# A change to a kernel

A Trainium2 kernel in raw Bass. Each change is traced through the code before it is run; then its result is given, and at the end why.

## The inputs

The reference program's inputs, by name, type and shape:

~~~text
x: float32 [8192, 64]
adj: float32 [8192, 8192]
L0_gnn_W: float32 [2, 128, 64]
L1_gnn_weight: float32 [64, 64]
L1_gnn_bias: float32 [64]
L2_gnn_u: float32 [8192, 64]
L3_gnn_W: float32 [64, 128]
~~~

## The kernel

This version passes the check below. Parts that the changes do not touch are left out, as marked.

~~~python
import concourse.bass as bass
from concourse import mybir
from contextlib import ExitStack
N = 8192
F = 64
P = 128
BLOCK = 512
NB = N // BLOCK
TPB = BLOCK // P
SQUARE = 32
QUARTERS = P // SQUARE
SQUARES = BLOCK // SQUARE
HALF = BLOCK // 2
NT = N // P
SWEEPS = 5
GROUP = 4
NGROUPS = NT // GROUP
X_LOADS = ((0, 0, 4), (1, 4, 8), (3, 8, 16))
SLOT = TPB * BLOCK
SHARED = 5
RING = 8
SLOTS = SHARED + RING
TURN = (14, 15)
FILL_UP = {2: (6, 7, 8, 9, 10, 11, 12, 13), 4: (7, 8, 9, 10, 11, 12, 13)}
FILLS = {2: (1, 1, 3, 1, 1, 1), 4: (3, 1, 2, 1, 0, 0)}
FILL_DOWN = (1, 3, 4, 5, 6, 2, 7, 8, 9)
REUSED_WITHIN = 12
RETAINED = ((NB - 1, NB - 4), (NB - 1, NB - 3), (NB - 1, NB - 2), (NB - 1, NB - 1), (NB - 2, NB - 2))
FILL_LAST = tuple((NB - 1, j) for j in range(NB - 5, NB))
DEGREES_AT = {11: (12, 16), 7: (8, 12), 3: (4, 8), 0: (1, 4)}
DEGREES_LAST = (0, 1)
SHARE = 1.0
TOGETHER = 2
READY_AT = 4
SEVEN_SWEEPS = (2, 3)
SEVENS_OVER = 7
PLAIN_FIRST = 3
SEVENS_BEFORE_PLAIN = 2
PLAIN_END = {(3, NB - 1): 3}
SUMS = 2
COLUMNS = 14
EPS = 1e-5
P_DROP = 0.1
WITH_OWN_OPERAND = (1, 2, 5)
FIRST_CONSTS = 2
LATER_CONSTS = 6
CONSTS_AT = 3
class Row:
    def __init__(self, r):
        self.r = r
        self.sweep = r // NB + 1
        at = r % NB
        upwards = self.sweep in (2, 4, 5)
        self.i = i = NB - 1 - at if upwards else at
        self.half = (self.sweep - 1) % 2
        self.own = self.sweep in WITH_OWN_OPERAND
        self.single = {1: [*range(i + 1, NB), i], 3: [] if i else [i], 5: [*range(i, -1, -1)]}.get(self.sweep, [])
        self.double = {1: [*range(max(0, i - 2), i)], 2: [*range(NB - 1, i, -1)], 3: [*range(i)], 4: [*range(NB - 1, i, -1)]}\
            .get(self.sweep, [])
        self.sevens = []
        if self.sweep in SEVEN_SWEEPS and len(self.double) > SEVENS_OVER:
            first, end = PLAIN_FIRST, len(self.double) - PLAIN_END.get((self.sweep, i), 1)
            between = first + SEVENS_BEFORE_PLAIN
            self.sevens = [j for n, j in enumerate(self.double) if first <= n < end and n != between]
ROWS = [Row(r) for r in range(SWEEPS * NB)]
ROW_OF = {(row.sweep, row.i): row for row in ROWS}
class Block:
    def __init__(self, number, row, j, kind, first, last):
        self.number, self.row, self.j, self.kind, self.first, self.last = number, row, j, kind, first, last
        self.seven = kind == "double" and j in row.sevens
def make_plan():
    plan, count = [], [0]
    def extend(steps):
        for step in steps:
            if callable(step):
                step()
            else:
                plan.append(step)
    def blocks(row, js, kind, at=None):
        for n, j in enumerate(js):
            extend((at or {}).get(n, []))
            whole = {"single": row.single, "double": row.double}.get(kind, js)
            plan.append(("block", Block(count[0], row, j, kind, j == whole[0], j == whole[-1])))
            count[0] += 1
        extend((at or {}).get(len(js), []))
    def late(sweep, i, js, taken=True):
        blocks(ROW_OF[sweep, i], js, "late")
        taking = ("added", plan[-1][1])
        if taken:
            plan.append(taking)
        return taking
    def early(i, js):
        blocks(ROW_OF[1, i], js, "early")
        plan.append(("added_both", plan[-1][1]))
    def row_of(row, post_at, hoisted=False, between=None):
        n_single = 0 if hoisted else len(row.single)
        total = n_single + len(row.double)
        before = [("post", ROWS[row.r - 1])] if row.r % NB or row.sweep == SWEEPS else []
# ... lines 99 to 121 left out
    def upwards(sweep, between=None):
        bottom, before = ROW_OF[sweep, NB - 1], ROW_OF[sweep - 1, NB - 1]
        fill = [*FILL_UP[sweep]]
        fills = FILLS[sweep]
        def fill_with(n, taken=True):
            takings = []
            for _ in range(n):
                i = fill.pop()
                takings.append(late(sweep, i, [i], taken))
            return takings
# ... lines 132 to 168 left out
    def downwards(row):
        if row.sweep == 3 and row.i >= 1 and row.i - 1 not in FILL_UP[4] and row.i - 1 not in TURN:
            late(4, row.i - 1, [row.i - 1])
    for row in ROWS[:NB]:
# ... lines 173 to 215 left out
    for row in ROWS[2 * NB + 3: 3 * NB]:
# ... lines 217 to 221 left out
    def of_sweep_5(i, n):
        done = i + 1 if n >= READY_AT else i + 2
        def some():
            due[0] += 1 / SHARE
            ready = {k: [j for j in js if j >= done and (k, j) not in FILL_LAST] for k, js in open_blocks.items()}
            while due[0] >= TOGETHER and any(ready.values()):
                k = max(ready, key=lambda k: (min(len(ready[k]), TOGETHER), max([0, *ready[k]]), k))
                js = ready.pop(k)[:TOGETHER]
                due[0] -= len(js)
                open_blocks[k] = [j for j in open_blocks[k] if j not in js]
                late(SWEEPS, k, js)
        def own():
            known = [low for at, (low, _) in DEGREES_AT.items() if at > i or at == i and n > 2]
            if known and n in (3, 5, 7) and unturned and unturned[0].i >= max(done, min(known)):
                plan.append(("turn", unturned.pop(0)))
        return [some, own]
    upwards(4, of_sweep_5)
    unposted = [ROWS[4 * NB - 1]]
    for row in ROWS[4 * NB:]:
        row.single = open_blocks[row.i]
        steps = []
        if row.i == NB - 1 or row.i == NB - 2 or row.i % 2:
            steps = [("post", of) for of in unposted]
            unposted = []
        unposted.append(row)
        if len(row.single) == 1:
            blocks(row, row.single, "single")
            plan.append(("first", row))
            plan.extend(steps)
        else:
            blocks(row, row.single, "single", {1: steps})
            plan.append(("first", row))
        if row.i == 15:
            plan.append(("close_upper", row))
        if row.i == 14:
            plan.append(("degree", row))
        if row.i == 13:
            plan.extend(("scale", of) for of in unturned)
        if row.i == 9:
            plan.extend(("turn", of) for of in unturned)
        if row.i == 5:
            plan.extend(("turn_rest", of) for of in unturned)
    for row in unposted:
        plan.append(("post", row))
    return plan
def with_sevens(plan):
    every = [b for what, b in plan if what == "block" and b.seven]
    columns = {(b.row.sweep, b.j) for b in every}
    rows = [row for row in ROWS if row.sevens]
    steps, made = [], 0
    for what, of in plan:
        steps.append((what, of))
        if what == "post" and (of.sweep, of.i) in columns:
            steps.append(("combine", of))
        elif what == "block" and of.seven:
            n = every.index(of)
            of_row = [b for b in every if b.row is of.row]
            if of is of_row[-1]:
                steps.append(("mix", of.row))
            following = every[n + SUMS:n + SUMS + 1]
            if of is not of_row[-1] and following and following[0].row is of.row:
                steps.append(("sums7", following[0]))
        elif of in rows and what == ("post" if of.r % NB == NB - 1 else "doubles"):
            steps.append(("mixed", of))
    return with_first_sums(steps, every)
def with_first_sums(steps, every):
    rows = [row for row in ROWS if row.sevens]
    firsts = {row.r: [b for b in every if b.row is row][:SUMS] for row in rows}
    out = []
    for what, of in steps:
        out.append((what, of))
        if what == "mixed" and of.r + 1 in firsts:
            out.extend(("sums7", b) for b in firsts[of.r + 1])
        elif what == "block" and of.kind == "double" and of.first and of.row in rows and of.row.r - 1 not in firsts:
            out.extend(("sums7", b) for b in firsts[of.row.r])
    return out
def used(row, kind, plan):
    return next(b.number for what, b in plan if what == "block" and b.row is row and b.kind == kind and b.last) + 1
PLAN = with_sevens(make_plan())
BLOCKS = [block for what, block in PLAN if what == "block"]
ADDED = [last for what, last in PLAN if what in ("added", "added_both")]
LOWER_BLOCKS = [b for b in BLOCKS if b.row.sweep == 1 and b.kind != "late" and b.j <= b.row.i]
UPPER_BLOCKS = [b for b in BLOCKS if b.row.sweep == 4 and b.kind == "double"]
DEGREE_BLOCKS = LOWER_BLOCKS + UPPER_BLOCKS
LOWER_OF = {i: [b for b in LOWER_BLOCKS if b.row.i == i] for i in range(NB)}
UPPER_OF = {i: [b for b in UPPER_BLOCKS if b.row.i == i] for i in range(NB)}
PARTS = 2
DEGREE_GROUPS = [*DEGREES_AT.values(), DEGREES_LAST]
def folded_with(rows):
    order = [("lower", b.row.i) for b in LOWER_BLOCKS if b is LOWER_OF[b.row.i][-1]]
    order += [("upper", b.row.i) for b in UPPER_BLOCKS if b is UPPER_OF[b.row.i][-1]]
    return max(n + 1 for n, (_, i) in enumerate(order) if rows[0] <= i < rows[1])
def degree_group(row):
    if row.sweep == SWEEPS:
        return len(DEGREE_GROUPS) - 1
    return [*DEGREES_AT].index(row.i)
class Load:
    def __init__(self, first):
        self.uses, self.slot, self.turn = [first], None, None
def make_loads():
    loads, of, latest = [], [], {}
    for b in BLOCKS:
        at = b.row.i, b.j
        load = latest.get(at)
        near = load and b.number - load.uses[-1].number <= REUSED_WITHIN
        if load and not load.uses[0].seven and (near or b.row.sweep == SWEEPS and at in RETAINED):
            load.uses.append(b)
        else:
            load = latest[at] = Load(b)
            loads.append(load)
        of.append(load)
    return loads, of
def place_loads(loads):
    opened = max(b.number for b in BLOCKS if b.seven)
    free = {slot: -1 if slot >= SHARED else opened for slot in range(SLOTS)}
    turns = {slot: 0 for slot in range(SLOTS)}
    for load in loads:
        first = load.uses[0].number
        slot = min((slot for slot in free if free[slot] < first), key=lambda slot: (free[slot], slot))
        load.slot, load.turn = slot, turns[slot]
        turns[slot] += 1
        free[slot] = load.uses[-1].number
LOADS, LOAD_OF = make_loads()
place_loads(LOADS)
SEVEN_ROWS = [row for row in ROWS if row.sevens]
SEVEN_BLOCKS = [b for b in BLOCKS if b.seven]
COMBINED = [(row.sweep, row.i) for what, row in PLAN if what == "combine"]
def sums_place(sweep, j):
    return sorted({j for s, j in COMBINED if s == sweep}).index(j)
def rows_with_doubles(r):
    return sum(bool(row.double) for row in ROWS[: r + 1])
def rows_with_first(r):
    return sum(bool(row.single or not row.double) for row in ROWS[: r + 1])
def turned_by_tensor(row):
    return row.sweep == 2 and row.i == NB - 1
def closed_by_tensor(row):
    return row.sweep != 4 or row.i > NB - 4
def posts(r):
    return sum(closed_by_tensor(row) for row in ROWS[: r + 1])
def rows_turned_back(r):
    return sum(not closed_by_tensor(row) for row in ROWS[: r + 1])
def rows_with_own(r):
    return sum(turned_by_tensor(row) for row in ROWS[: r + 1])
def rows_in_squares(r):
    return sum(row.own and not turned_by_tensor(row) for row in ROWS[: r + 1])
def added_to(row):
    return max([n + 1 for n, last in enumerate(ADDED) if last.row is row], default=0)
SPARE = [("spare", 0), ("spare", 1)]
SINGLE = [("single_acc", 0), ("single_acc", 1)]
IDLE_FOR = 24
def make_places():
    singles = {bank: [] for bank in SINGLE}
    for n, (what, of) in enumerate(PLAN):
# ... lines 375 to 380 left out
    place_of, before, last, first = {}, {}, {}, None
    for n, (what, of) in enumerate(PLAN):
# ... lines 383 to 406 left out
        before[key] = [last[bank][1]] if bank in last else []
        last[bank] = (n, use)
    return place_of, before
PLACE_OF, USED_BEFORE = make_places()
def make_begun():
    begun, fresh, held_over, count = set(), set(), {}, 0
    for what, of in PLAN:
        if what in ("added", "added_both"):
# ... lines 415 to 426 left out
FRESH, HELD_OVER = make_begun()
def gnn_kernel(nc, adj, x, w_both, w_own, bias, u, identity, ones, out):
    f32 = mybir.dt.float32
    ALU = mybir.AluOpType
    ACT = mybir.ActivationFunctionType
    ctx = ExitStack()
    with ctx:
        def sb(name, shape):
            return ctx.enter_context(nc.sbuf_tensor(name, shape, f32))
        def bank(name):
            return ctx.enter_context(nc.psum_tensor(name, [P, BLOCK], f32))
        def sem(name):
            return ctx.enter_context(nc.semaphore(name))
# ... lines 440 to 443 left out
        sums, both = single_acc
        store = sb("store", [P, SLOTS * SLOT])
        operand = sb("operand", [P, NT, 2 * F])
        partial = sb("partial", [P, NB, BLOCK])
        resid = sb("resid", [P, NT, F])
        w_stack = sb("w_stack", [P, SWEEPS, F])
        bias_sb = sb("bias_sb", [P, F])
        ident = sb("ident", [P, P])
        fold_sb = sb("fold_sb", [P, P])
        lane = sb("lane", [P, SQUARE])
        stack = sb("stack", [P, 2, BLOCK])
        scaled = sb("scaled", [P, 2, TPB, F])
        deg_part = sb("deg_part", [P, 2 * BLOCK])
        deg_quarter = sb("deg_quarter", [P, PARTS, NB, SQUARES])
        deg_plus = sb("deg_plus", [P, NB, TPB])
        rdeg = sb("rdeg", [P, NT])
        keep = sb("keep", [P, TPB, F])
        for_layer = sb("for_layer", [P, 2, TPB, F])
        tanh_out = for_layer
        u_in = for_layer
        centred = sb("centred", [P, GROUP, F])
        by_node = sb("by_node", [P, TPB, F])
        stats = sb("stats", [P, 2, GROUP, 6])
        moments = sb("moments", [P, 2, GROUP, 2])
        sd = sb("sd", [P, 2, GROUP])
        rsd = sb("rsd", [P, GROUP])
        eps = sb("eps", [P, 1])
        banks = {"spare": spare, "single_acc": single_acc}
        def bank_of(key):
            name, n = PLACE_OF[key]
            return banks[name][n]
        mixing = scaled[:, :, :, :].rearrange("p s t f -> p (s t f)")
        def inside(at, *dims):
            base = store[:, at:at + 1]
            return bass.AP(base.tensor, base.offset, [base.ap[0], *([step, count] for step, count in dims), [1, HALF]])
        def sums_at(b):
            return SEVEN_BLOCKS.index(b) % SUMS * 3 * BLOCK
        def block_sums(b):
            at = sums_at(b)
            return inside(at, (BLOCK, 2)), inside(at + HALF, (BLOCK, 2)), inside(at + 2 * BLOCK, (HALF, 2))
        def operand_sums(sweep, j):
            at = SUMS * 3 * BLOCK + sums_place(sweep, j) * 4 * 2 * F
            return [store[:, at + n * 2 * F:at + (n + 1) * 2 * F].rearrange("p (t f) -> p t f", t=2) for n in range(4)]
        def below(i):
            return store[:, i * BLOCK:(i + 1) * BLOCK]
        loaded = [sem(f"loaded{i}") for i in range(SLOTS)]
        x_loaded = [sem(f"x_loaded{i}") for i in range(len(X_LOADS))]
        first_consts = sem("first_consts")
        later_consts = sem("later_consts")
# ... lines 493 to 526 left out
        first_product_saved = sem("first_product_saved")
        mix_done = sem("mix_done")
        sevens_taken = sem("sevens_taken")
        weights_cleared = sem("weights_cleared")
        def data_of(b):
            at = LOAD_OF[b.number].slot * SLOT
            return store[:, at:at + SLOT]
        def wait_loaded(wait_ge, b):
            load = LOAD_OF[b.number]
            wait_ge(loaded[load.slot], 16 * (load.turn + 1))
        def wait_saved(wait_ge, r):
            first = rows_with_doubles(min(r, NB - 1))
            if r < NB and first:
                wait_ge(partial_added, first)
            if r >= NB and rows_with_doubles(r) > first:
                wait_ge(partial_saved, rows_with_doubles(r) - first)
        def wait_partial(wait_ge, row):
            if row.sweep == 1:
                return
            before = ROW_OF[row.sweep - 1, row.i]
            if before.double:
                wait_saved(wait_ge, before.r)
            if before.sevens:
                wait_ge(sevens_taken, SEVEN_ROWS.index(before) + 1)
        def wait_operand(wait_ge, sweep, j):
            if sweep == 1:
                wait_ge(first_ready, j * TPB // GROUP + 1)
            elif sweep == 2:
                wait_ge(tanh_ready, ROW_OF[1, j].r + 1)
            else:
                wait_ge(norm_ready, ROW_OF[sweep - 1, j].r + 1 - NB)
        def tiles(i):
            return slice(i * TPB, (i + 1) * TPB)
        def half_of(half):
            return slice(half * F, (half + 1) * F)
        def nodes_of(half):
            return slice(half * HALF, (half + 1) * HALF)
        block = ctx.enter_context(nc.Block())
        @block.sync
        def _(sp):
            last_in = {}
            for n, load in enumerate(LOADS):
                b = load.uses[0]
                for piece, (at, first, end) in enumerate(X_LOADS):
                    if at == n:
                        cut = slice(first * GROUP, end * GROUP)
                        sp.dma_start(resid[:, cut, :], x[:, cut, :]).then_inc(x_loaded[piece], 16)
                old = last_in.get(load.slot)
                if old:
                    sp.wait_ge(blocks_used, old.uses[-1].number + 1)
                    for use in old.uses:
                        if use in DEGREE_BLOCKS:
                            sp.wait_ge(deg_added, DEGREE_BLOCKS.index(use) + 1)
                elif load.slot < SHARED:
                    sp.wait_ge(blocks_used, SEVEN_BLOCKS[-1].number + 1)
                last_in[load.slot] = load
                sp.dma_start(store[:, load.slot * SLOT:(load.slot + 1) * SLOT], adj[b.row.i, b.j])\
                    .then_inc(loaded[load.slot], 16)
        @block.gpsimd
        def _(pool):
            pool.memset(w_stack[:, 2:4, :], 0.0).then_inc(weights_cleared, 1)
            pool.memset(deg_quarter[:, 1:], 0.0).then_inc(deg_cleared, 1)
            for row in ROWS:
                if row.sweep == 3:
                    pool.wait_ge(norm_ready, row.r - 1 - NB)
                    pool.dma_start(u_in[:, row.r % 2], u[:, tiles(row.i), :]).then_inc(u_loaded[row.r % 2], 16)
        @block.tensor
        def _(pe):
            waited = {}
            def wait_new(semaphore, value):
                if waited.get(semaphore.name, 0) < value:
                    waited[semaphore.name] = value
                    pe.wait_ge(semaphore, value)
            def tiles_of(b):
                return data_of(b).rearrange("p (t i) -> p t i", t=TPB)
            def one_product(b, acc):
                stream = tiles_of(b)
                for t in range(TPB):
                    for h in range(2):
                        last = nc.tensor.matmul(
                            acc[half_of(h), 0:HALF], operand[:, b.j * TPB + t, half_of(b.row.half)],
                            stream[:, t, nodes_of(h)], start=b.first and t == 0, stop=b.last and t == TPB - 1)
                return last
            def single(b):
                if b.first:
                    wait_place(("single", b.row.r))
                return one_product(b, single_acc[b.row.r % 2])
            def wait_place(key):
                for what, of in USED_BEFORE[key]:
                    if what == "added":
                        wait_new(added_taken, ADDED.index(of) + 1)
                    elif what == "turn":
                        wait_new(own_ready, rows_with_own(of.r))
                    elif what == "single":
                        wait_new(first_taken, rows_with_first(of.r))
                    elif what == "seven":
                        wait_new(sevens_taken, SEVEN_ROWS.index(of) + 1)
                    else:
                        wait_new(deg_taken, degree_group(of) + 1)
            def two_products(b, acc):
                stream = tiles_of(b)
                for t in range(TPB):
                    for half in range(2):
                        last = nc.tensor.matmul(
                            acc[half_of(half), :], operand[:, b.j * TPB + t, half_of(half)], stream[:, t, :],
                            start=b.first and t == 0, stop=b.last and t == TPB - 1)
                return last
# ... lines 634 to 657 left out
            def double(b):
                if b.seven:
                    return seven_products(b)
                if b.first and rows_with_doubles(b.row.r - 2):
                    wait_new(sums_ready, rows_with_doubles(b.row.r - 2))
                    wait_saved(wait_new, b.row.r - 2)
                return two_products(b, double_acc[b.row.r % 2])
            group_bank = [None]
            def early_or_late(b):
                if b.first:
                    wait_place(b.number)
                    group_bank[0] = bank_of(b.number)
                return (two_products if b.kind == "early" else one_product)(b, group_bank[0])
            def turn(row):
                wait_new(later_consts, 16 * LATER_CONSTS)
                wait_operand(wait_new, row.sweep, row.i)
                wait_place(("turn", row.r))
                acc = bank_of(("turn", row.r))
                for k in range(2):
                    for h in range(2):
                        t = 2 * h + k
                        last = nc.tensor.matmul(acc[half_of(h), k * P:(k + 1) * P], operand[:, row.i * TPB + t, half_of(row.half)], ident[:, :], start=True, stop=True)
                last.then_inc(turned, 1)
# ... lines 681 to 714 left out
            def degrees(row):
                first, end = DEGREE_GROUPS[degree_group(row)]
                wait_new(fold_made, 1)
                wait_new(deg_cleared, 1)
                wait_new(deg_squared, folded_with((first, end)))
                wait_place(("degree", row.r))
                acc = bank_of(("degree", row.r))
                for part in range(PARTS):
                    last = nc.tensor.matmul(acc[:, 0:(end - first) * SQUARES], fold_sb[:, :],
                                            deg_quarter[:, part, first:end].rearrange("p i b -> p (i b)"), start=part == 0, stop=part == PARTS - 1)
                last.then_inc(deg_summed, 1)
            for what, of in PLAN:
                if what == "block":
                    wait_operand(wait_new, of.row.sweep, of.j)
                    if of.kind in ("double", "early"):
                        wait_operand(wait_new, of.row.sweep + 1, of.j)
                    wait_loaded(wait_new, of)
                    multiply = {"single": single, "double": double, "early": early_or_late, "late": early_or_late}
                    multiply[of.kind](of).then_inc(blocks_used, 1)
                elif what == "turn" and turned_by_tensor(of):
                    turn(of)
                elif what == "post" and closed_by_tensor(of):
                    post(of)
                elif what == "degree":
                    degrees(of)
        @block.scalar
        def _(act):
            deviations = [0]
            def deviation(n, slot):
                deviations[0] += 1
                act.wait_ge(var_ready, deviations[0])
                nc.scalar.activation(sd[:, slot, 0:n], moments[:, slot, 0:n, 1], ACT.Sqrt, bias=eps[:, 0:1]).then_inc(sd_ready, 1)
            def scale_own(row):
                wait_operand(act.wait_ge, row.sweep, row.i)
                act.wait_ge(deg_taken, 1 + next(n for n, (first, end) in enumerate(DEGREE_GROUPS) if first <= row.i < end))
                if row.r >= (SWEEPS - 1) * NB + 2:
                    act.wait_ge(squares_ready, rows_in_squares(row.r - 2))
                for t in range(TPB):
                    last = nc.scalar.activation(scaled[:, row.r % 2, t], operand[:, row.i * TPB + t, half_of(row.half)],
                                                ACT.Copy, scale=deg_plus[:, row.i, t:t + 1])
                last.then_inc(own_scaled, 1)
            act.wait_ge(eps_set, 1)
            for g in range(2):
                deviation(GROUP, g % 2)
            act.wait_ge(weights_cleared, 1)
            upper, lower = half_of(0), half_of(1)
            act.dma_start(w_stack[upper, 0, :], w_both[upper, 0, :]).then_inc(first_consts, 16)
            act.dma_start(w_stack[lower, 0, :], w_own[upper, 0, :]).then_inc(first_consts, 16)
            def load_constants():
                act.dma_start(w_stack[upper, 2:SWEEPS:2, :], w_both[upper, 2:SWEEPS:2, :]).then_inc(later_consts, 16)
                act.dma_start(w_stack[upper, 1, :], w_own[lower, 0, :]).then_inc(later_consts, 16)
                act.dma_start(w_stack[lower, 1:4:2, :], w_both[lower, 1:4:2, :]).then_inc(later_consts, 16)
                act.dma_start(w_stack[lower, 4, :], w_own[lower, 1, :]).then_inc(later_consts, 16)
                for to, of in ((bias_sb, bias), (ident, identity)):
                    act.dma_start(to[:], of[:]).then_inc(later_consts, 16)
            for g in range(2, NGROUPS):
                deviation(GROUP, g % 2)
            for what, row in PLAN:
                if what in ("block", "added", "added_both", "combine", "sums7", "mixed", "close_upper", "degree"):
                    continue
                slot = row.r % 2
                if what == "mix":
                    n = SEVEN_ROWS.index(row)
                    act.wait_ge(blocks_used, max(b.number for b in SEVEN_BLOCKS if b.row is row) + 1)
                    if n:
                        act.wait_ge(mix_done, n)
                    nc.scalar.copy(mixing[half_of(row.half), :], both[half_of(1 - row.half), :]).then_inc(first_product_saved, 1)
                elif what == "doubles" and row.sweep > 1:
                    act.wait_ge(blocks_used, used(row, "double", PLAN))
                    other = half_of(1 - row.half)
                    nc.scalar.copy(partial[other, row.i, :], double_acc[slot][other, :]).then_inc(partial_saved, 1)
                elif what == "scale" or what == "turn" and row.sweep == SWEEPS and row is not ROWS[-1]:
                    scale_own(row)
                elif what == "turn" and turned_by_tensor(row):
# ... lines 789 to 793 left out
                elif what == "post":
# ... lines 795 to 801 left out
                    if row.sweep in (2, 3, 4):
                        deviation(TPB, 0)
                    if row.sweep == SWEEPS:
                        if row is ROWS[-1]:
                            act.wait_ge(half_done, 1)
                            first = slice(row.i * TPB, row.i * TPB + TPB // 2)
# ... lines 808 to 814 left out
            for slot in range(2):
                act.wait_ge(out_stored[slot], 16 * (NB // 2 + slot))
        @block.vector
        def _(dve):
            steps = [0]
            def link(instruction):
                steps[0] += 1
                instruction.then_inc(step, 1)
                dve.wait_ge(step, steps[0])
            norms = [0]
            def variances(values, n, slot):
                for t in range(n):
                    last = nc.vector.bn_stats(stats[:, slot, t, :], values[:, t, :])
                link(last)
                for t in range(n):
                    last = nc.vector.bn_aggr(moments[:, slot, t, :], stats[:, slot, t, :])
                last.then_inc(var_ready, 1)
            def normalize(values, n, slot):
                norms[0] += 1
                dve.wait_ge(sd_ready, norms[0])
                link(nc.vector.reciprocal(rsd[:, 0:n], sd[:, slot, 0:n]))
                for t in range(n):
                    last = nc.vector.tensor_scalar(centred[:, t, :], values[:, t, :], moments[:, slot, t, 0:1],
                                                   rsd[:, t:t + 1], ALU.subtract, ALU.mult)
                link(last)
            def first_variances(g):
                dve.wait_ge(x_loaded[next(n for n, (_, _, end) in enumerate(X_LOADS) if g < end)], 16)
                variances(resid[:, g * GROUP:(g + 1) * GROUP, :], GROUP, g % 2)
            def first_operand(g):
                if g + 1 < NGROUPS:
                    first_variances(g + 1)
                cut = slice(g * GROUP, (g + 1) * GROUP)
                normalize(resid[:, cut, :], GROUP, g % 2)
                nc.vector.tensor_scalar_max(operand[:, cut, 0:F], centred[:, :, :], 0.0).then_inc(first_ready, 1)
            def make_folding():
                dve.wait_ge(later_consts, 16 * LATER_CONSTS)
                link(nc.vector.reduce_sum(lane[:, :], ident[:, :].rearrange("p (q r) -> p r q", q=QUARTERS),
                                          axis=mybir.AxisListType.X))
                nc.vector.tensor_copy(fold_sb[:, :].rearrange("p (q r) -> p q r", q=QUARTERS),
                                      lane[:, :].unsqueeze(1).to_broadcast([P, QUARTERS, SQUARE])).then_inc(fold_made, 1)
            folds = [0]
            def fold(part, i, sums):
                folds[0] += 1
                nc.vector.transpose(deg_part[:, BLOCK:], sums).then_inc(deg_turned, 1)
                dve.wait_ge(deg_turned, folds[0])
                if folds[0] == 1:
                    dve.wait_ge(deg_cleared, 1)
                nc.vector.reduce_sum(deg_quarter[:, part, i, :], deg_part[:, BLOCK:].rearrange("p (b c) -> p b c", c=SQUARE),
                                     axis=mybir.AxisListType.X).then_inc(deg_squared, 1)
                dve.wait_ge(deg_squared, folds[0])
            def add_lower(n, b):
                data, mine = data_of(b), LOWER_OF[b.row.i]
                wait_loaded(dve.wait_ge, b)
                nc.vector.tensor_tensor(deg_part[:, :], data[:, 0:2 * BLOCK], data[:, 2 * BLOCK:], ALU.add).then_inc(deg_added, 1)
                dve.wait_ge(deg_added, n + 1)
                to = below(b.row.i)
                if b is mine[0]:
                    link(nc.vector.tensor_tensor(to, deg_part[:, 0:BLOCK], deg_part[:, BLOCK:], ALU.add))
                else:
                    link(nc.vector.tensor_tensor(to, to, deg_part[:, 0:BLOCK], ALU.add))
                    link(nc.vector.tensor_tensor(to, to, deg_part[:, BLOCK:], ALU.add))
                if b is mine[-1]:
                    fold(0, b.row.i, to)
            def add_upper(n, b):
                acc, data, mine = deg_part[:, :], data_of(b), UPPER_OF[b.row.i]
                wait_loaded(dve.wait_ge, b)
                if b is mine[0]:
                    nc.vector.tensor_tensor(acc, data[:, 0:2 * BLOCK], data[:, 2 * BLOCK:], ALU.add).then_inc(deg_added, 1)
                else:
                    link(nc.vector.tensor_tensor(acc, acc, data[:, 0:2 * BLOCK], ALU.add))
                    nc.vector.tensor_tensor(acc, acc, data[:, 2 * BLOCK:], ALU.add).then_inc(deg_added, 1)
                dve.wait_ge(deg_added, n + 1)
                if b is mine[-1] and b.row.i:
                    close_upper(b.row.i)
            def close_upper(i):
                link(nc.vector.tensor_tensor(deg_part[:, 0:BLOCK], deg_part[:, 0:BLOCK], deg_part[:, BLOCK:], ALU.add))
                fold(1, i, deg_part[:, 0:BLOCK])
            def add_to(to, got, fresh):
                if fresh:
                    return nc.vector.tensor_copy(to, got)
                return nc.vector.tensor_tensor(to, got, to, ALU.add)
            def turn_in_squares(row, features=range(F // SQUARE)):
                if row.sweep == SWEEPS:
                    dve.wait_ge(own_scaled, row.r + 1 - (SWEEPS - 1) * NB)
                    before = ROW_OF[SWEEPS - 1, row.i]
                    dve.wait_ge(*((sums_ready, rows_with_doubles(before.r)) if before.double else (first_taken, rows_with_first(before.r))))
                    own, stacked = scaled[:, row.r % 2], partial[:, row.i, :]
                else:
                    if row.r >= 2:
# ... lines 904 to 914 left out
            def wait_stack(row):
                if closed_by_tensor(ROWS[row.r - 2]):
                    dve.wait_ge(posted, posts(row.r - 2))
                else:
                    dve.wait_ge(turned_back, rows_turned_back(row.r - 2))
            def turn_back(row):
                dve.wait_ge(sums_ready, rows_with_doubles(row.r))
                for c in range(F // SQUARE):
                    at = row.half * F + c * SQUARE
                    sums = stack[at:at + SQUARE, row.r % 2, :].rearrange("p (t n) -> p t n", t=TPB)
                    for q in range(QUARTERS):
                        part = slice(q * SQUARE, (q + 1) * SQUARE)
                        last = nc.vector.transpose(by_node[part, :, c * SQUARE:(c + 1) * SQUARE], sums[:, :, part])
                last.then_inc(turned_back, 1)
                dve.wait_ge(turned_back, rows_turned_back(row.r))
            def take_first(row):
                if row.double and not row.single:
                    return
                if 2 <= row.r < (SWEEPS - 1) * NB:
                    wait_stack(row)
                part = half_of(row.half)
                stacked = partial[part, row.i, :] if row.sweep == SWEEPS else stack[part, row.r % 2, :]
                if row.single:
                    dve.wait_ge(blocks_used, used(row, "single", PLAN))
# ... lines 939 to 953 left out
                last.then_inc(first_taken, 1)
            def combine(row):
                sweep, j = row.sweep, row.i
                if sweep != SEVEN_SWEEPS[0]:
# ... lines 958 to 982 left out
            def mix(row):
# ... lines 984 to 987 left out
                if added_to(row):
                    dve.wait_ge(added_taken, added_to(row))
                dve.wait_ge(blocks_used, max(b.number for b in SEVEN_BLOCKS if b.row is row) + 1)
                stacked = stack[mine, row.r % 2, :]
                nc.vector.tensor_tensor(stacked, sums[mine, :], partial[mine, row.i, :], ALU.add)
# ... lines 993 to 996 left out
                by_halves = stacked.rearrange("p (h i) -> p h i", h=2)
                nc.vector.tensor_tensor(by_halves, by_halves, common.unsqueeze(1).to_broadcast([F, 2, HALF]), ALU.add).then_inc(mix_done, 1)
            def mixed(row):
                n = SEVEN_ROWS.index(row)
                mine, other = half_of(row.half), half_of(1 - row.half)
                wait_saved(dve.wait_ge, row.r)
                dve.wait_ge(mix_done, n + 1)
                part = partial[other, row.i, :]
                by_halves = part.rearrange("p (h i) -> p h i", h=2)
                second = part[:, nodes_of(1)]
                link(nc.vector.tensor_tensor(part, sums[other, :], part, ALU.add))
                link(nc.vector.tensor_tensor(by_halves, both[other, nodes_of(0)].unsqueeze(1).to_broadcast([F, 2, HALF]), by_halves, ALU.add))
                link(nc.vector.tensor_tensor(second, both[mine, nodes_of(0)], second, ALU.add))
                nc.vector.tensor_tensor(second, sums[mine, nodes_of(1)], second, ALU.add).then_inc(sevens_taken, 1)
            def take_doubles(row):
                part, other = half_of(row.half), half_of(1 - row.half)
# ... lines 1013 to 1017 left out
                else:
# ... lines 1019 to 1024 left out
                    if row.sevens:
                        dve.wait_ge(mix_done, SEVEN_ROWS.index(row) + 1)
                        before = stack[part, row.r % 2, :]
                last = nc.vector.tensor_tensor(stack[part, row.r % 2, :], got[part, :], before, ALU.add)
# ... lines 1029 to 1032 left out
            def take_added(last, count):
                row = last.row
                dve.wait_ge(blocks_used, last.number + 1)
                wait_partial(dve.wait_ge, row)
                if count:
                    dve.wait_ge(added_taken, count)
                got = bank_of(("taken", last.number))
                for h in range(2):
                    adding = add_to(partial[half_of(row.half), row.i, nodes_of(h)], got[half_of(h), 0:HALF],
                                    ("added", count, row.sweep) in FRESH)
                adding.then_inc(added_taken, 1)
            def take_both(last, count):
                dve.wait_ge(blocks_used, last.number + 1)
                if count:
                    dve.wait_ge(added_taken, count)
                got = bank_of(("taken", last.number))
                add_to(partial[:, last.row.i, :], got[:, :], ("added", count, 1) in FRESH).then_inc(added_taken, 1)
            def take_degrees(row):
                n = degree_group(row)
                first, end = DEGREE_GROUPS[n]
                dve.wait_ge(deg_summed, n + 1)
                got = bank_of(("degree", row.r))[:, 0:(end - first) * SQUARES]\
                    .rearrange("p (i t q) -> p i t q", i=end - first, q=QUARTERS)
                for q in range(QUARTERS):
                    part = slice(q * SQUARE, (q + 1) * SQUARE)
                    last = nc.vector.tensor_scalar_add(deg_plus[part, first:end], got[part, :, :, q], 1.0)
                last.then_inc(deg_taken, 1)
                dve.wait_ge(deg_taken, n + 1)
                link(nc.vector.reciprocal(rdeg[:, first * TPB:end * TPB], deg_plus[:, first:end, :].rearrange("p i t -> p (i t)")))
            def finish(row):
                slot, k = row.r % 2, row.r % NB
                got = natural[slot][:, 0:TPB * F].rearrange("p (t f) -> p t f", t=TPB)
                value = resid[:, tiles(row.i), :]
                if row.sweep == 2:
                    dve.wait_ge(tanh_ready, row.r + 1)
                    link(nc.vector.tensor_tensor(value, value, tanh_out[:, slot], ALU.add))
                if row.sweep == 3:
                    dve.wait_ge(u_loaded[slot], 16 * (k // 2 + 1))
                    dve.wait_ge(later_consts, 16 * LATER_CONSTS)
                    nc.vector.tensor_scalar(keep[:, :, :], u_in[:, slot], P_DROP, 1.0 / (1.0 - P_DROP),
                                            ALU.is_ge, ALU.mult)
                    with_bias = bias_sb[:, :].unsqueeze(1).to_broadcast([P, TPB, F])
                    link(nc.vector.tensor_tensor(value, value, with_bias, ALU.add))
                if not closed_by_tensor(row):
                    turn_back(row)
                    got = by_node[:, :, :]
                if row.sweep in (3, 4):
                    if closed_by_tensor(row):
                        dve.wait_ge(posted, posts(row.r))
                    nc.vector.tensor_tensor(value, got, value, ALU.add).then_inc(natural_taken, 1)
                    dve.wait_ge(natural_taken, row.r + 1 - 2 * NB)
                if row.sweep in (2, 4):
                    variances(value, TPB, 0)
                    normalize(value, TPB, 0)
                    nc.vector.tensor_scalar_max(operand[:, tiles(row.i), 0:F], centred[:, 0:TPB, :], 0.0)\
                        .then_inc(norm_ready, 1)
                if row.sweep == 3:
                    variances(value, TPB, 0)
                    normalize(value, TPB, 0)
                    nc.vector.scalar_tensor_tensor(operand[:, tiles(row.i), F:2 * F], centred[:, 0:TPB, :], 0.0,
                                                   keep[:, :, :], ALU.max, ALU.mult).then_inc(norm_ready, 1)
                if row.sweep == SWEEPS:
                    if row is ROWS[-1]:
                        dve.wait_ge(half_posted, 1)
                    else:
                        dve.wait_ge(posted, posts(row.r))
                    for t in range(TPB):
                        if row is ROWS[-1] and t == TPB // 2:
                            last.then_inc(half_done, 1)
                            dve.wait_ge(posted, posts(row.r))
                            got = double_acc[0][:, 0:TPB * F].rearrange("p (t f) -> p t f", t=TPB)
                        at = row.i * TPB + t
                        last = nc.vector.scalar_tensor_tensor(value[:, t, :], got[:, t, :], rdeg[:, at:at + 1],
                                                              value[:, t, :], ALU.mult, ALU.add)
                    last.then_inc(natural_taken, 1)
# ... lines 1108 to 1112 left out
            for what, of in PLAN:
                if what == "block":
                    if of in LOWER_BLOCKS:
                        add_lower(DEGREE_BLOCKS.index(of), of)
                    elif of in UPPER_BLOCKS:
                        add_upper(DEGREE_BLOCKS.index(of), of)
                elif what == "turn" and not turned_by_tensor(of):
                    turn_in_squares(of, range(F // SQUARE - 1) if of is ROWS[-1] else range(F // SQUARE))
                elif what == "turn_rest":
                    turn_in_squares(of, range(F // SQUARE - 1, F // SQUARE))
                elif what == "first":
                    take_first(of)
                    if of.r == 2 * NB:
                        make_folding()
                elif what == "combine":
                    combine(of)
                elif what == "sums7":
                    make_sums(of)
                elif what == "mix":
                    mix(of)
                elif what == "mixed":
                    mixed(of)
                elif what == "doubles":
                    take_doubles(of)
                elif what == "added":
                    take_added(of, count)
                    count += 1
                elif what == "added_both":
                    take_both(of, count)
                    count += 1
                elif what == "post" and of.sweep > 1:
                    finish(of)
                elif what == "close_upper":
                    close_upper(0)
                elif what == "degree":
                    take_degrees(of)
def kernel(x, adj, L0_gnn_W, L1_gnn_weight, L1_gnn_bias, L2_gnn_u, L3_gnn_W):
    import numpy as np
    from concourse import bacc
    from concourse.bass_utils import run_bass_kernel_spmd
    def by_partition(a):
        return np.ascontiguousarray(np.asarray(a).reshape(NT, P, F).transpose(1, 0, 2))
    w0, w1 = np.asarray(L0_gnn_W)
    w3 = np.asarray(L3_gnn_W).T
    eye = np.eye(F, dtype=np.float32)
    both = [w0[:F], w1[:F], np.asarray(L1_gnn_weight), eye, w3[F:]]
    arrays = {
        "adj": np.ascontiguousarray(
            np.asarray(adj).reshape(NB, BLOCK, NB, TPB, P).transpose(0, 2, 4, 3, 1)
        ).reshape(NB, NB, P, TPB * BLOCK),
        "x": by_partition(x),
        "w_both": np.ascontiguousarray(np.stack([np.concatenate([w, w]) for w in both], axis=1)),
        "w_own": np.ascontiguousarray(np.stack([np.concatenate([w0[F:], w1[F:]]), np.concatenate([w3[:F], w3[:F]])], axis=1)),
        "bias": np.ascontiguousarray(np.broadcast_to(np.asarray(L1_gnn_bias), (P, F))),
        "u": by_partition(L2_gnn_u),
        "identity": np.eye(P, dtype=np.float32),
        "ones": np.ones((P, 1), np.float32),
    }
    nc = bacc.Bacc("TRN2", target_bir_lowering=False, num_devices=1)
    aps = {name: nc.dram_tensor("in_" + name, a.shape, mybir.dt.float32, kind="ExternalInput").ap()
           for name, a in arrays.items()}
    aps["out"] = nc.dram_tensor("out_rows", (P, NT, F), mybir.dt.float32, kind="ExternalOutput").ap()
    gnn_kernel(nc, **aps)
    got = run_bass_kernel_spmd(nc, [{"in_" + name: a for name, a in arrays.items()}], core_ids=[0])
    rows = got.results[0]["out_rows"]
    return np.ascontiguousarray(np.asarray(rows).transpose(1, 0, 2)).reshape(N, F)
~~~

## The check

Each version is built for the chip and then run in the instruction-level simulator with its race detector on. The run must end, and the outputs must be finite and agree with the reference within bounds. A version can fail by a data race, a semaphore race, a deadlock, NaN or inf, wrong values, a read of memory that it has not written, or a refusal by the build. The simulator fills memory that was never written with NaN and refuses most reads of bytes that still belong to an earlier tile.

## Change 1, to the kernel above

~~~diff
--- before.py
+++ after.py
@@ -25,18 +25,18 @@
 FILLS = {2: (1, 1, 3, 1, 1, 1), 4: (3, 1, 2, 1, 0, 0)}
 FILL_DOWN = (1, 3, 4, 5, 6, 2, 7, 8, 9)
 REUSED_WITHIN = 12
-RETAINED = ((NB - 1, NB - 4), (NB - 1, NB - 3), (NB - 1, NB - 2), (NB - 1, NB - 1), (NB - 2, NB - 2))
+RETAINED = ()
 FILL_LAST = tuple((NB - 1, j) for j in range(NB - 5, NB))
-DEGREES_AT = {11: (12, 16), 7: (8, 12), 3: (4, 8), 0: (1, 4)}
-DEGREES_LAST = (0, 1)
+DEGREES_AT = {11: (0, NB)}
 SHARE = 1.0
 TOGETHER = 2
 READY_AT = 4
-SEVEN_SWEEPS = (2, 3)
+UPPER_SWEEP = 2
+SEVEN_SWEEPS = (3, 4)
 SEVENS_OVER = 7
 PLAIN_FIRST = 3
 SEVENS_BEFORE_PLAIN = 2
-PLAIN_END = {(3, NB - 1): 3}
+PLAIN_END = {}
 SUMS = 2
 COLUMNS = 14
 EPS = 1e-5
@@ -251,10 +251,6 @@
         else:
             blocks(row, row.single, "single", {1: steps})
             plan.append(("first", row))
-        if row.i == 15:
-            plan.append(("close_upper", row))
-        if row.i == 14:
-            plan.append(("degree", row))
         if row.i == 13:
             plan.extend(("scale", of) for of in unturned)
         if row.i == 9:
@@ -301,19 +297,17 @@
 BLOCKS = [block for what, block in PLAN if what == "block"]
 ADDED = [last for what, last in PLAN if what in ("added", "added_both")]
 LOWER_BLOCKS = [b for b in BLOCKS if b.row.sweep == 1 and b.kind != "late" and b.j <= b.row.i]
-UPPER_BLOCKS = [b for b in BLOCKS if b.row.sweep == 4 and b.kind == "double"]
+UPPER_BLOCKS = [b for b in BLOCKS if b.row.sweep == UPPER_SWEEP and b.kind == "double"]
 DEGREE_BLOCKS = LOWER_BLOCKS + UPPER_BLOCKS
 LOWER_OF = {i: [b for b in LOWER_BLOCKS if b.row.i == i] for i in range(NB)}
 UPPER_OF = {i: [b for b in UPPER_BLOCKS if b.row.i == i] for i in range(NB)}
 PARTS = 2
-DEGREE_GROUPS = [*DEGREES_AT.values(), DEGREES_LAST]
+DEGREE_GROUPS = [*DEGREES_AT.values()]
 def folded_with(rows):
     order = [("lower", b.row.i) for b in LOWER_BLOCKS if b is LOWER_OF[b.row.i][-1]]
     order += [("upper", b.row.i) for b in UPPER_BLOCKS if b is UPPER_OF[b.row.i][-1]]
     return max(n + 1 for n, (_, i) in enumerate(order) if rows[0] <= i < rows[1])
 def degree_group(row):
-    if row.sweep == SWEEPS:
-        return len(DEGREE_GROUPS) - 1
     return [*DEGREES_AT].index(row.i)
 class Load:
     def __init__(self, first):
@@ -770,7 +764,7 @@
             for g in range(2, NGROUPS):
                 deviation(GROUP, g % 2)
             for what, row in PLAN:
-                if what in ("block", "added", "added_both", "combine", "sums7", "mixed", "close_upper", "degree"):
+                if what in ("block", "added", "added_both", "combine", "sums7", "mixed", "degree"):
                     continue
                 slot = row.r % 2
                 if what == "mix":
@@ -884,7 +878,7 @@
                     link(nc.vector.tensor_tensor(acc, acc, data[:, 0:2 * BLOCK], ALU.add))
                     nc.vector.tensor_tensor(acc, acc, data[:, 2 * BLOCK:], ALU.add).then_inc(deg_added, 1)
                 dve.wait_ge(deg_added, n + 1)
-                if b is mine[-1] and b.row.i:
+                if b is mine[-1]:
                     close_upper(b.row.i)
             def close_upper(i):
                 link(nc.vector.tensor_tensor(deg_part[:, 0:BLOCK], deg_part[:, 0:BLOCK], deg_part[:, BLOCK:], ALU.add))
@@ -1142,8 +1136,6 @@
                     count += 1
                 elif what == "post" and of.sweep > 1:
                     finish(of)
-                elif what == "close_upper":
-                    close_upper(0)
                 elif what == "degree":
                     take_degrees(of)
 def kernel(x, adj, L0_gnn_W, L1_gnn_weight, L1_gnn_bias, L2_gnn_u, L3_gnn_W):
~~~

### Trace

1. Hunks in order.
   - Constants: `RETAINED` is emptied, which affects load reuse and slots. `DEGREES_AT` becomes `{11: (0, NB)}`, one degree group 256 columns wide. `UPPER_SWEEP = 2`, `SEVEN_SWEEPS = (3, 4)` and `PLAIN_END = {}` move the upper degree sums and the seven-product blocks.
   - Sweep 5 plan: the `close_upper` and `degree` steps are gone.
   - `UPPER_BLOCKS` uses `UPPER_SWEEP`, `DEGREE_GROUPS` loses its last entry, and `degree_group` loses its sweep 5 branch.
   - Scalar: one name is dropped from the skipped steps.
   - Vector: `add_upper` closes row 0 itself, and the dispatch of `close_upper` is gone.

2. Degree sums in sweep 2. `UPPER_OF[i]` for i = 14..0 holds the sweep 2 doubles. None is seven now, since `SEVEN_SWEEPS` excludes 2. The last block of each row calls `close_upper`, giving 15 folds into `deg_quarter[:, 1, i]`. Row 15 has no upper blocks, and its part 1 stays zero from `pool.memset(deg_quarter[:, 1:], 0.0)`. Is row 0 folded twice? No: the sweep 5 step is removed. `LOWER_OF` is unchanged, and its sums in `below(i)` occupy columns 0..8191 in sweep 1. The loader waits on `DEGREE_BLOCKS.index(use) + 1` for the new set too. This closes.

3. Degree group. The matmul output is `acc[:, 0:(16 - 0) * 16]`, 256 fp32, inside a bank of 512. The moving slice `deg_quarter[:, part, 0:16]` is also 256 wide. `folded_with((0, 16))` gives 16 lower + 15 upper = 31, and `fold` increments `deg_squared` 31 times. `fold_made` comes from `make_folding` at row 32's `first` step, sweep 3's first row. The step that plans `degree` for sweep 4 row 11 is among the left-out lines. `scale_own` asks for `deg_taken` >= 1 for every row, which `take_degrees` gives. `rdeg` and `deg_plus` are written for all 16 rows in that one call. This closes on the printed lines.

4. Seven-product blocks. Sweep 3 rows 8..15 take n = 3, 4, 6 up to len - 2; row 15 takes j = 3, 4, 6..13. Sweep 4 rows 7..0 have doubles 15 down to i + 1. Row 7 has 8 doubles and sevens at n = 3, 4, 6. Row 6 has 9, sevens at 3, 4, 6, 7. Row 0 has 15, sevens at 3, 4, 6..13.
   Each sweep has 10 columns at most. `operand_sums` ends at 3072 + 10 * 512 = 8192, below 10240, where the unshared slots begin. The shared slots open only after the last seven block, now in sweep 4: `opened` and `sp.wait_ge(blocks_used, SEVEN_BLOCKS[-1].number + 1)` both follow. The bodies of `combine`, `make_sums` and `seven_products` are left out, so nothing is claimed of them.

5. What else do sevens share? `mixing = scaled[:, :, :, :].rearrange("p s t f -> p (s t f)")`: 2 * 4 * 64 = 512 columns, both slots of `scaled`. The scalar engine writes it at every `mix` with `nc.scalar.copy(mixing[half_of(row.half), :], both[...])`. For sweep 4, half = 1, so partitions 64..127 of both slots are written.
   `scaled` is also written by `scale_own` for sweep 5 rows: `scaled[:, row.r % 2, t]`, all 128 partitions. It is read by the vector engine in `turn_in_squares`: `own, stacked = scaled[:, row.r % 2], partial[:, row.i, :]`.

6. Do the two uses overlap in time? `upwards(4, of_sweep_5)` puts the sweep 5 `turn` steps among the blocks of sweep 4. Formerly the sevens were in sweeps 2 and 3, before any of these turns. Now rows 7..0 of sweep 4 have both `mix` and possible turns.
   For row 7, `known = [0]`, as 11 > 7. At n = 3, `done` is 9; at n = 5 it is 8. A turn at n = 5 needs `unturned[0].i >= 8`. Row 8's `norm_ready` belongs to that range at the earliest, so if the queue has kept up, row 8 is turned there. If it lags, an earlier row is. For row 6 at n = 5 the candidate is row 7 or an earlier-lagging one. The initial list is left out, but the sweep 5 `scale` of all remaining rows has only two slots, so most rows must turn during sweep 4, the later ones inside rows 7..0.

7. Scalar write after vector read: is it ordered? Take row 7, `turn` at n = 5. Scalar runs `scale_own`, increments `own_scaled`, and later reaches `mix` after the block at n = 6. Its waits there are `blocks_used` past the last seven block and `mix_done` >= n. Neither names `squares_ready`.
   Could `blocks_used` imply the vector's read is done? The last seven block (n = 6) needs its sums. `with_sevens` places `sums7` for `every[n + SUMS]`, so the sums for the n = 6 block are placed after the block at n = 3, ahead of the turn at n = 5. The tensor engine can finish n = 6 while the vector engine is still in, or before, `turn_in_squares`. `mix_done` >= n covers earlier rows' mixes only. No edge is found.
   Row 6 is the same: sevens 3, 4, 6, 7, last sums after n = 4, turn at n = 5 later. In row 0 the last sums come after n = 11, so turns at 3..7 are behind it and that row closes in this direction.

8. Other direction: is `mixing` read by the vector engine before `scale_own` writes again? `scale_own` waits on `norm_ready` of the row being turned, `deg_taken`, and `squares_ready` for the turn two rows back. None is `mix_done`. A turn placed after a `mix` and before that row's post would overwrite the saved product; in row 7 position 7 lies after `mix` at n = 6. The exact position of posts is left out, so this second form is only possible.

9. Does queue order rescue step 7? The writer is ScalarE and the reader VectorE. The Trainium skill's architecture page says the engines run in parallel and synchronize only through semaphores, and that unsynced concurrent access to the same memory is a real hazard. The left-out lines of `turn_in_squares` run on the vector engine and cannot add a wait to the scalar `mix` branch, which is printed whole.

10. Other faults. Slot pressure: sweeps 2 and 3 already ran mostly with 8 slots; sweep 4 now does too, and sevens are never extended by reuse. Bank placement is left out. Deadlock: the added turns and mixes follow one plan order on both engines, and `own_scaled` precedes the vector's turn; no cycle shows.

11. Weighing. The double use of `scaled` is the only fault found. In sweep 4 rows 7 and 6 the scalar copy into `mixing` has no order against the vector read of the same bytes by a sweep 5 turn. A race detector would meet that before the output comparison. Wrong values would be a consequence of it, and a placement refusal remains a smaller possibility in unseen lines. The forecast is a data race.

Verdict before the run: it fails with a data race (chance of passing: 7 in 100).

### Result

The version failed with a data race.

~~~text
RaceCondition: Single-core race (core 0)
WRITE(scaled) without proper synchronization with prior op READ(scaled) which is DVE instruction #2526, but this WRITE is only synchronized with DVE instructions through #2521.
Prior Instruction I-16438 : DVE StreamTranspose out=[dt.float32@partial_set+528448:[[8192, 32], [128, 4], [1, 32]]] in=[dt.float32@scaled_set+33024:[[512, 32], [64, 4], [1, 32]]] 
Current Instruction I-11347 : ACT TensorCopy wait:S[mix_done]>=8 out=[dt.float32@scaled_set+32768:[[512, 64], [1, 512]]] in=[dt.float32@single_acc1_set:[[512, 64], [1, 512]]]  update:S[first_product_saved]++1
~~~

## Trying a fix

Step 7 holds: ACT I-11347, waiting for `mix_done` >= 8, is sweep 4 row 7's copy, and DVE #2526 reads slot 1 for sweep 5 row 8. Separate storage for `mixing` also removes step 8's reverse overwrite, which a `squares_ready` wait in `mix` would leave open.

~~~diff
--- before.py
+++ after.py
@@ -467,5 +467,5 @@
             name, n = PLACE_OF[key]
             return banks[name][n]
-        mixing = scaled[:, :, :, :].rearrange("p s t f -> p (s t f)")
+        mixing = sb("mixing", [P, BLOCK])[:, :]
         def inside(at, *dims):
             base = store[:, at:at + 1]
~~~

The mix and the turns no longer share bytes; `mix_done` still orders successive mixes, and `squares_ready` still guards `scaled`. The new tensor adds 2048 bytes per partition. The printed tensors total about 209.3 KB, so about 211.4 KB stands against about 212,800 bytes, if no left-out line allocates SBUF. The remaining risk is a second fault from moving the sevens into sweep 4, in bank placement or left-out bodies. That keeps the forecast below certainty. Chance of passing: 77 in 100.

The patched version passed the check.

The patch cures the fault: the copy no longer writes into `scaled`, and no wait is added. It gives up 2048 bytes per partition and nothing of the change. The passing run, not repeated on a chip, also bears out the space estimate. The cause counts "step 8's reverse overwrite" as left open by a `squares_ready` wait, but likely no turn falls there, so that wait before the copy would serve too.

## Why change 1 failed

The deciding rule is the Trainium skill's architecture page: engines run in parallel and only semaphores order them. In the passing kernel the sevens ended in sweep 3, so ACT's queue held every `mix` before any sweep 5 `scale_own`. A chip could overwrite row 8's scaled operand before the transpose reads it (not run).

The trace in hindsight. The forecast was right, and step 7 decided it: its order in row 7 is the one the run met. Step 6's claim that most rows must turn during sweep 4 was a guess, since the initial `unturned` is not printed; the message settles it for row 8. Step 8 left its second form open, and its example in row 7 likely does not arise: with row 8 turned at n = 5, the next row of sweep 5's descending order is at most 7, while `done` at n = 7 is 8, so position 7 of row 7 holds no turn. The vector's read of `mixing` itself is in left-out lines. The doubts about `combine`, `make_sums`, `seven_products`, bank placement and slots in steps 4 and 10 end, as far as this check reaches, with the patched version, which keeps those parts.

To carry over. When a phase moves to another sweep, list every buffer it borrows under another name. For each one, check whether the owner is now live in that sweep, and whether the waits, directly or through a chain, put each use's write after the other use's last access.
